# Two graph layers with typed convolution, experts, attention and slice attention

A Trainium2 kernel in raw Bass, and a series of changes to it. Each change is traced through the code, then its result is given.

Five engine programs run side by side: the sync queue loads weights and stores the output, GPSIMD runs its own program, and the tensor, scalar and vector engines compute on 625 nodes held as five chunks of 128 rows. Every product goes to the single PSUM tensor `PS` of eight banks of 512 fp32 columns, seen as `R.banks` by bank or as `R.flat` by column. The scalar and vector engines copy or reduce the results into SBUF buffers, whose offsets `layout` assigns and reuses from phase to phase. Many products use a high and a low part of each operand and three matmuls for near-fp32 accuracy. Ordering between engines rests on named semaphores: producers increment them on completion, and consumers wait for counts, many of them derived from a loop index.

## The inputs

The reference program's inputs, by name, type and shape:

~~~text
x: float32 [625, 256]
src: int32 [20625]
dst: int32 [20625]
edge_type_8: int32 [20625]
L0_gnn_W1: float32 [8, 256, 256]
L0_gnn_self_w1: float32 [256, 256]
L0_gnn_b1: float32 [256]
L0_gnn_W2: float32 [8, 256, 256]
L0_gnn_self_w2: float32 [256, 256]
L0_gnn_b2: float32 [256]
L0_ffn_Wg: float32 [8, 256]
L0_ffn_bg: float32 [8]
L0_ffn_W1: float32 [8, 1024, 256]
L0_ffn_b1: float32 [8, 1024]
L0_ffn_W2: float32 [8, 256, 1024]
L0_ffn_b2: float32 [8, 256]
L1_gnn_W: float32 [256, 256]
L1_gnn_a_src: float32 [4, 64]
L1_gnn_a_dst: float32 [4, 64]
L1_ffn_W_fx: float32 [256, 512]
L1_ffn_b_fx: float32 [512]
L1_ffn_W_x: float32 [256, 512]
L1_ffn_b_x: float32 [512]
L1_ffn_W_slice: float32 [64, 64]
L1_ffn_b_slice: float32 [64]
L1_ffn_W_q: float32 [64, 64]
L1_ffn_W_k: float32 [64, 64]
L1_ffn_W_v: float32 [64, 64]
L1_ffn_W_out: float32 [512, 256]
L1_ffn_b_out: float32 [256]
L1_ffn_temperature: float32 [1, 8, 1, 1]
~~~

## The kernel

This version passes the check below. Parts that the changes do not touch are left out, as marked.

~~~python
from collections import namedtuple
from contextlib import ExitStack
import concourse.bass as bass
from concourse import mybir
P = 128
F32 = mybir.dt.float32
F32R = mybir.dt.float32r
F16 = mybir.dt.float16
BF16 = mybir.dt.bfloat16
I32 = mybir.dt.int32
U32 = mybir.dt.uint32
ALU = mybir.AluOpType
ACT = mybir.ActivationFunctionType
AX = mybir.AxisListType
NODES, DIM, EDGES, TYPES = 625, 256, 20625, 8
CH = -(-NODES // P)
NP = CH * P
LAST = NODES - (CH - 1) * P
KD = DIM // P
HALF = NP // 2
TILES = 3
GE = TILES * P
GROUPS = -(-EDGES // GE)
FULL_ROWS = EDGES // GE
REST = EDGES - FULL_ROWS * GE
WIN = 16
KEYS = TYPES * WIN
WINDOWS = NP // WIN
OUTSIDE = 5000
EXPERTS, HID = 8, 1024
HB = HID // P
HRING = 4
HEADS1, HD1 = 4, 64
HEADS2, HD2, SLICES = 8, 64, 64
INNER = HEADS2 * HD2
IB = INNER // P
LN_EPS = 1e-5
NEG = -1e30
class Place:
    pass
def layout(nc):
    at = Place()
    at.pos = -(-nc.sbuf_base // 64) * 64
    size = {F32: 4, F32R: 4, F16: 2, BF16: 2, I32: 4, U32: 4}
    def put(name, shape, dt):
        n = size[dt]
        for s in shape[1:]:
            n *= s
        t = nc.alloc_sbuf_tensor_at(name, shape, dt, offset=at.pos)
        at.pos += -(-n // 64) * 64
        return t
    T = Place()
    T.X = put("X", [P, CH, DIM], F32)
    T.xn = put("xn", [P, CH, DIM], F32)
    T.xTh = put("xTh", [P, KD, NP], F32R)
    T.xTl = put("xTl", [P, KD, NP], F32R)
    T.stats = put("stats", [P, CH, 6], F32)
    T.mv = put("mv", [P, CH, 2], F32)
    T.std = put("std", [P, CH], F32)
    T.rstd = put("rstd", [P, CH], F32)
    T.eps = put("eps", [P, 1], F32)
    T.ident = put("ident", [P, P], F32)
    shared = at.pos
    T.A = put("A", [P, CH, TYPES, NP], F16)
    T.wh0 = put("wh0", [P, TYPES + 1, KD, DIM], F32R)
    T.wl0 = put("wl0", [P, TYPES + 1, KD, DIM], F32R)
    after_w0 = at.pos
    T.wh1 = put("wh1", [P, TYPES + 1, KD, DIM], F32R)
    T.wl1 = put("wl1", [P, TYPES + 1, KD, DIM], F32R)
    T.raw = put("raw", [P, TYPES + 1, KD, DIM], F32)
    T.xp = put("xp", [P, 3, CH, DIM], BF16)
    T.xr = put("xr", [P, CH, DIM], F32)
    T.b_bc = put("b_bc", [P, 2, DIM], F32)
    over = at.pos
    T.ei = put("ei", [GROUPS, 3, GE], I32)
    T.ef = put("ef", [GROUPS, 4, GE], F32)
    T.dvalid = T.ef[:, 3, :]
    T.dlim = put("dlim", [GROUPS, 4], F32)
    T.eT = put("eT", [P, 4, TILES, GROUPS], F32)
# ... lines 80 to 89 left out
    T.fits = put("fits", [1, 1], I32)
    end1 = at.pos
    at.pos = over
    T.yh = put("yh", [P, 2, NP], F32R)
    T.yl = put("yl", [P, 2, NP], F32R)
    T.C = put("C", [P, CH, NP], F32)
    end1 = max(end1, at.pos)
    assert end1 <= nc.sbuf_usable_end, end1
    c_pos = over + 2 * 2 * NP * 4
    at.pos = shared
    T.ewh0 = put("ewh0", [P, 2 * HID + HB * DIM], F32R)
    assert at.pos <= after_w0
    at.pos = shared + 2 * CH * TYPES * NP
    T.stg = put("stg", [P, 2, 2 * HID + HB * DIM], F32)
    assert at.pos <= after_w0
    T.ewl0 = put("ewl0", [P, 2 * HID + HB * DIM], F32R)
    T.ewh1 = put("ewh1", [P, 2 * HID + HB * DIM], F32R)
    T.ewl1 = put("ewl1", [P, 2 * HID + HB * DIM], F32R)
    assert at.pos <= over
    at.pos = shared + 16384
    T.ht = put("ht", [P, HRING, NP], F32)
    T.hh = put("hh", [P, HRING, NP], F32R)
    T.hl = put("hl", [P, HRING, NP], F32R)
    T.b1 = put("b1", [P, EXPERTS * HB], F32)
    T.b2 = put("b2", [EXPERTS, DIM], F32)
    assert at.pos <= shared + 2 * CH * TYPES * NP
    at.pos = c_pos + CH * NP * 4
    T.wg = put("wg", [P, 1, KD, EXPERTS], F32)
    T.bg = put("bg", [P, EXPERTS], F32)
# ... lines 119 to 126 left out
    T.combT = put("combT", [EXPERTS, NP], F32)
    assert at.pos <= nc.sbuf_usable_end, at.pos
    at.pos = shared
    T.w3 = put("w3", [P, KD, DIM], F32)
    T.w3h = put("w3h", [P, KD, DIM], F32R)
# ... lines 132 to 152 left out
    T.o3 = put("o3", [P, CH, HD1], F32)
    assert at.pos <= c_pos, (at.pos, c_pos)
    T.wfx = put("wfx", [P, KD, INNER], F32)
    T.wfxh = put("wfxh", [P, KD, INNER], F32R)
# ... lines 157 to 168 left out
    T.ones = put("ones", [P, HD2], F32)
    assert at.pos <= c_pos, (at.pos, c_pos)
    at.pos = shared
    T.fx = put("fx", [P, CH, INNER], F32)
    T.xm = put("xm", [P, IB, NP], F32)
    T.lg = put("lg", [P, CH, INNER], F32)
    T.sm = put("sm", [P, 4, CH * HEADS2], F32)
    T.sw = put("sw", [P, CH, INNER], F32)
    T.swT = put("swT", [P, IB, NP], F32)
    T.nrm = put("nrm", [HD2, 2, INNER], F32)
    T.tok = put("tok", [HD2, INNER], F32)
    T.qk = put("qk", [HD2, 2, INNER], F32)
    T.v = put("v", [SLICES, INNER], F32)
    T.at = put("at", [SLICES, 3, INNER], F32)
    T.ats = put("ats", [SLICES, 3, HEADS2], F32)
    T.atT = put("atT", [SLICES, INNER], F32)
    T.osT = put("osT", [HD2, INNER], F32)
    T.M = put("M", [P, IB, DIM], F32)
    T.bounds = (at.pos,)
    return T
SEMAPHORES = """
x_zero x_in ei_set e_in b_in raw_in raw_free w_ready const_ready a_zero
ln_stats ln_aggr ln_std ln_rstd ln_out
tr_done xTh_ready xTl_ready
ef_ready ef_step eT_done eT_ready base_done base_step base_ready
oh_ready counts_done staged added key_step w16_step A_built
xp_step xr_step xp_ready y_done yh_ready yl_ready out_done acc_read layer_step c_step C_built
stg0_in stg1_in ewh_ready ewl_ready experts_done
gate_in gate_const gate_mm gate_step gate_exp comb_ready combT_done combT_ready b2_done b2_added eb_in
h_done ht_ready hh_ready hl_ready h_used yacc_done yacc_added
w3_in w3_ready asrc_ready hp_done hp_ready hpT_done hpT_ready es_done es_ready ed_step
ct_done ct_ready negm_ready mes_step m_ready t_ready lk_ready ex_ready pr_ready pT_done pT_ready agg_done
o3_step x3_ready
w4_in wfx_ready wx_ready w4_const fx_done fx_ready xm_done xm_ready temp_step lg_done lg_step sm_exp sw_ready
swT_done swT_ready tok_done tok_step tok_ready qkv_done qkv_ready al_done al_step al_exp at_ready
atT_done atT_ready osT_done osT_ready M_done M_ready out4_done y_ready stored
""".split()
def program(nc, D, out):
    T = layout(nc)
    with ExitStack() as ctx:
        S = namedtuple("Semaphores", SEMAPHORES)(*[ctx.enter_context(nc.semaphore(n)) for n in SEMAPHORES])
        PS = ctx.enter_context(nc.psum_tensor("PS", [P, 8, 512], F32))
        block = ctx.enter_context(nc.Block())
        R = Place()
        R.banks = PS
        R.flat = PS[:, :, :].rearrange("p b n -> p (b n)")
        @block.sync
        def _(sp):
            load_everything(sp, nc, S, T, D, out)
        @block.gpsimd
        def _(pool):
            pool_program(pool, nc, S, T)
        @block.scalar
        def _(act):
            act_program(act, nc, S, T, R)
        @block.tensor
        def _(pe):
            pe_program(pe, nc, S, T, R)
        @block.vector
        def _(dve):
            dve_program(dve, nc, S, T, R)
def chunks(t, c):
    return P if c < CH - 1 else LAST
def load_everything(sp, nc, S, T, D, out):
    full = (CH - 1) * P
    sp.wait_ge(S.x_zero, 1)
    sp.dma_start(T.X[:, 0:CH - 1, :], D.x[0:full, :].rearrange("(c p) d -> p c d", p=P)).then_inc(S.x_in, 16)
    sp.dma_start(T.X[0:LAST, CH - 1, :], D.x[full:NODES, :]).then_inc(S.x_in, 16)
    sp.wait_ge(S.ei_set, 1)
    for n, e in enumerate((D.dst, D.edge_type_8, D.src)):
        sp.dma_start(T.ei[0:FULL_ROWS, n, :], e[0:FULL_ROWS * GE].rearrange("(g e) -> g e", e=GE)).then_inc(S.e_in, 16)
        sp.dma_start(T.ei[FULL_ROWS:FULL_ROWS + 1, n, 0:REST],
                     e[FULL_ROWS * GE:EDGES].rearrange("(g e) -> g e", g=1)).then_inc(S.e_in, 16)
    for n, (w, self_w, b) in enumerate(((D.L0_gnn_W1, D.L0_gnn_self_w1, D.L0_gnn_b1),
                                        (D.L0_gnn_W2, D.L0_gnn_self_w2, D.L0_gnn_b2))):
        if n:
            sp.wait_ge(S.raw_free, 1)
        for k in range(KD):
            sp.dma_start(T.raw[:, 0:TYPES, k, :],
                         w[:, k * P:(k + 1) * P, :].rearrange("r p o -> p r o")).then_inc(S.raw_in, 16)
        sp.dma_start(T.raw[:, TYPES, :, :], self_w.rearrange("(k p) o -> p k o", p=P)).then_inc(S.raw_in, 16)
        sp.dma_start(T.b_bc[:, n, :], b.partition_broadcast(P)).then_inc(S.b_in, 16)
    sp.wait_ge(S.A_built, 1)
    sp.dma_start(T.wg[:, 0, :, :], D.wgT.rearrange("(k p) e -> p k e", p=P)).then_inc(S.gate_in, 16)
    sp.dma_start(T.bg[:, :], D.L0_ffn_bg.partition_broadcast(P)).then_inc(S.gate_in, 16)
    def expert(e):
        s = e % 2
        arrived = (S.stg0_in, S.stg1_in)[s]
        sp.dma_start(T.stg[:, s, 0:2 * HID].rearrange("p (k h) -> p k h", k=KD),
                     D.w1T[e].rearrange("(k p) h -> p k h", p=P)).then_inc(arrived, 16)
        sp.dma_start(T.stg[:, s, 2 * HID:].rearrange("p (b o) -> p b o", b=HB),
                     D.w2T[e].rearrange("(b p) o -> p b o", p=P)).then_inc(arrived, 16)
    sp.wait_ge(S.out_done, 2 + 2 * TYPES)
    expert(0)
    expert(1)
    sp.wait_ge(S.y_done, 4 * TYPES)
    sp.wait_ge(S.C_built, 1)
    sp.dma_start(T.b1[:, :], D.b1T).then_inc(S.eb_in, 16)
    sp.dma_start(T.b2[:, :], D.L0_ffn_b2).then_inc(S.eb_in, 16)
    for e in range(2, EXPERTS):
        sp.wait_ge(S.ewl_ready, e - 1)
        expert(e)
    sp.wait_ge(S.experts_done, 1)
    sp.dma_start(T.w3[:, :, :], D.L1_gnn_W.rearrange("(k p) o -> p k o", p=P)).then_inc(S.w3_in, 16)
    sp.dma_start(T.adst[:, :], D.adst.partition_broadcast(P)).then_inc(S.w3_in, 16)
    sp.dma_start(T.asrc[:, :], D.asrcT).then_inc(S.w3_in, 16)
    sp.dma_start(T.wfx[:, :, :], D.L1_ffn_W_fx.rearrange("(k p) o -> p k o", p=P)).then_inc(S.w4_in, 16)
    sp.dma_start(T.wx[:, :, :], D.L1_ffn_W_x.rearrange("(k p) o -> p k o", p=P)).then_inc(S.w4_in, 16)
    sp.dma_start(T.wo[:, :, :], D.L1_ffn_W_out.rearrange("(h c) o -> c h o", c=HD2)).then_inc(S.w4_in, 16)
    for n, w in enumerate((D.L1_ffn_W_q, D.L1_ffn_W_k, D.L1_ffn_W_v)):
        sp.dma_start(T.wqkv[:, n, :], w).then_inc(S.w4_in, 16)
    sp.dma_start(T.bfx[:, :], D.L1_ffn_b_fx.partition_broadcast(P)).then_inc(S.w4_in, 16)
    sp.dma_start(T.bx[:, :], D.bxT).then_inc(S.w4_in, 16)
    sp.dma_start(T.bsl[:, :], D.L1_ffn_b_slice.partition_broadcast(P)).then_inc(S.w4_in, 16)
    sp.dma_start(T.bout[:, :], D.L1_ffn_b_out.partition_broadcast(P)).then_inc(S.w4_in, 16)
    sp.dma_start(T.temp[:, 0, :], D.temp.partition_broadcast(P)).then_inc(S.w4_in, 16)
    sp.wait_ge(S.w4_const, 1)
    for n in range(2):
        sp.dma_start(T.wsl[n * HD2:(n + 1) * HD2, n * HD2:(n + 1) * HD2], D.L1_ffn_W_slice).then_inc(S.w4_in, 16)
    sp.wait_ge(S.y_ready, CH)
    sp.dma_start(out[0:full, :].rearrange("(c p) d -> p c d", p=P), T.X[:, 0:CH - 1, :]).then_inc(S.stored, 16)
    sp.dma_start(out[full:NODES, :], T.X[0:LAST, CH - 1, :]).then_inc(S.stored, 16)
    sp.wait_ge(S.stored, 32)
W4_LOADS = 16 * 13
# ... lines 293 to 339 left out
def act_program(act, nc, S, T, R):
    A = nc.scalar
    def ln(n):
        if n == 0:
            act.wait_ge(S.const_ready, 1)
        act.wait_ge(S.ln_aggr, CH * (n + 1))
        A.activation(T.std[:, :], T.mv[:, :, 1], ACT.Sqrt, bias=T.eps[:, 0:1]).then_inc(S.ln_std, 1)
    def xT(n):
        act.wait_ge(S.tr_done, n + 1)
        A.activation(T.xTh[:, :, :].rearrange("p k n -> p (k n)"), R.flat[:, 0:KD * NP], ACT.Copy).then_inc(S.xTh_ready, 1)
    def split3(n):
        for part in range(3):
            if part == 0:
                act.wait_ge(S.ln_out if n == 0 else S.layer_step, CH if n == 0 else 2)
                src = T.xn
            else:
                act.wait_ge(S.xr_step, 2 * n + part)
                src = T.xr
            A.activation(T.xp[:, part, :, :], src[:, :, :], ACT.Copy).then_inc(S.xp_step, 1)
    def stage_counts(g0):
        with act.Fori(0, GROUPS // 2) as i:
            for b in range(2):
                act.wait_ge(S.counts_done, g0 + i * 2 + b + 3)
                act.wait_ge(S.added, g0 + i * 2 + b + 1)
                A.activation(T.add[:, b, :], R.flat[:, 1024 * b:1024 * b + CH * KEYS], ACT.Copy).then_inc(S.staged, 1)
    def layer(n):
        j0 = 2 * TYPES * n
        with act.Fori(0, TYPES) as r:
            for k in range(KD):
                act.wait_ge(S.y_done, r * 2 + (j0 + k + 1))
                act.wait_ge(S.out_done, r * 2 + (j0 + k + 1))
                A.activation(T.yh[:, k, :].rearrange("p (h n) -> p h n", h=2),
                             R.banks[:, 2 * k:2 * k + 2, 0:HALF], ACT.Copy).then_inc(S.yh_ready, 1)
    ln(0)
    xT(0)
# ... lines 375 to 380 left out
    with act.Else():
        with act.Fori(0, WINDOWS) as w:
            stage_counts(w * GROUPS)
    layer(0)
# ... lines 385 to 413 left out
    for k in range(KD):
        A.activation(T.hpT[:, k, :].rearrange("p (h n) -> p h n", h=2),
                     R.banks[:, 2 * k:2 * k + 2, 0:HALF], ACT.Copy).then_inc(S.hpT_ready, 1)
    for h in range(HEADS1):
        b = h % 2
        act.wait_ge(S.es_done, h + 1)
        A.activation(T.es[:, h, :].rearrange("p (h n) -> p h n", h=2),
                     R.banks[:, 2 * b:2 * b + 2, 0:HALF], ACT.Copy).then_inc(S.es_ready, 1)
    for c in range(CH):
        act.wait_ge(S.ct_done, c + 1)
        A.activation(T.CT[:, c, :], R.flat[:, 2048 + 1024 * (c % 2):2048 + 1024 * (c % 2) + NP],
                     ACT.Copy).then_inc(S.ct_ready, 1)
    def probs_T(j):
        act.wait_ge(S.pT_done, j + 1)
        if j >= 2:
            act.wait_ge(S.agg_done, j - 1)
        A.activation(T.pT[:, j % 2, :], R.flat[:, 1024 * (j % 2):1024 * (j % 2) + NP], ACT.Copy).then_inc(S.pT_ready, 1)
# ... lines 431 to 461 left out
    act.wait_ge(S.swT_done, 1)
    A.activation(T.swT[:, :, :].rearrange("p b n -> p (b n)"), R.flat[:, 1024:1024 + IB * NP], ACT.Copy).then_inc(S.swT_ready, 1)
    act.wait_ge(S.M_done, 1)
    A.activation(T.M[:, :, :].rearrange("p b n -> p (b n)"), R.flat[:, 0:IB * DIM], ACT.Copy).then_inc(S.M_ready, 1)
def pe_program(pe, nc, S, T, R):
    def mm3(o, lh, ll, rh, rl, start, stop, **kw):
        nc.tensor.matmul(o, lh, rh, start=start, stop=False, **kw)
        nc.tensor.matmul(o, lh, rl, start=False, stop=False, **kw)
        return nc.tensor.matmul(o, ll, rh, start=False, stop=stop, **kw)
    def transpose_x(n):
# ... lines 472 to 480 left out
        for k in range(KD):
            for c in range(CH):
                o = (k * CH + c) * P
                mm = nc.tensor.transpose(R.flat[:, o:o + P], T.xn[:, c, k * P:(k + 1) * P], T.ident[:, :])
        mm.then_inc(S.tr_done, 1)
    def edges():
        pe.wait_ge(S.ef_ready, 1)
        for n in range(4):
            for j in range(TILES):
                o = 2048 + (0 if n < 3 else 512) + ((n % 3) * TILES + j) * GROUPS
                mm = nc.tensor.transpose(R.flat[:, o:o + GROUPS], T.ef[:, n, j * P:(j + 1) * P],
                                         T.ident[0:GROUPS, 0:GROUPS])
        mm.then_inc(S.eT_done, 1)
        for n in range(2):
            o = 3072 + n * GROUPS
            mm = nc.tensor.transpose(R.flat[0:1, o:o + GROUPS], T.dlim[:, n:n + 1], T.ident[0:GROUPS, 0:GROUPS])
        mm.then_inc(S.base_done, 1)
    def counts(g0):
        with pe.Fori(0, GROUPS // 2) as i:
            for b in range(2):
                pe.wait_ge(S.oh_ready, g0 + i * 2 + b + 1)
                pe.wait_ge(S.staged, g0 + i * 2 + b + 1)
                for c in range(CH):
                    for j in range(TILES):
                        o = 1024 * b + c * KEYS
                        mm = nc.tensor.matmul(R.flat[:, o:o + KEYS], T.oh[:, b, j, c * P:(c + 1) * P],
                                              T.ko[:, b, j, :], start=(j == 0), stop=(j == TILES - 1))
                mm.then_inc(S.counts_done, 1)
    def layer(n):
        wh, wl = ((T.wh0, T.wl0), (T.wh1, T.wl1))[n]
        j0 = 2 * TYPES * n
        def acc(c):
            return R.flat[:, 2048 + c * DIM:2048 + (c + 1) * DIM]
        pe.wait_ge(S.w_ready, 2 * n + 2)
        pe.wait_ge(S.xTl_ready, n + 1)
        pe.wait_ge(S.xTh_ready, n + 1)
        for c in range(CH):
            for k in range(KD):
                x = slice(c * P, (c + 1) * P)
                mm3(acc(c), T.xTh[:, k, x], T.xTl[:, k, x], wh[:, TYPES, k, :], wl[:, TYPES, k, :],
                    start=(k == 0 and c % 2 == 0), stop=False, skip_group_check=True)
        pe.wait_ge(S.xp_step, 3 * (n + 1))
        def aggregate(r, k, j):
            pe.wait_ge(S.yl_ready, j + 1)
            for half in range(2):
                for c in range(CH):
                    for part in range(3):
                        mm = nc.tensor.matmul(
                            R.banks[:, 2 * k + half, 0:HALF], T.xp[:, part, c, k * P:(k + 1) * P],
                            (T.A[:, c, r, half * HALF:(half + 1) * HALF] if type(r) is int else
                             T.A[:, c, bass.ds(r, 1), half * HALF:(half + 1) * HALF].rearrange("p a n -> p (a n)")),
                            start=(c == 0 and part == 0), stop=(c == CH - 1 and part == 2))
            mm.then_inc(S.y_done, 1)
        def product(r, k, j, last=False):
            pe.wait_ge(S.yl_ready, j + 3)
            for c in range(CH):
                x = slice(c * P, (c + 1) * P)
                if type(r) is int:
                    h, l = wh[:, r, k, :], wl[:, r, k, :]
                else:
                    h = wh[:, bass.ds(r, 1), k, :].rearrange("p a n -> p (a n)")
                    l = wl[:, bass.ds(r, 1), k, :].rearrange("p a n -> p (a n)")
                mm = mm3(acc(c), T.yh[:, k, x], T.yl[:, k, x], h, l, start=False, stop=last, skip_group_check=True)
            mm.then_inc(S.out_done, 1)
        aggregate(0, 0, j0)
        with pe.Fori(0, TYPES - 1) as r:
            aggregate(r, 1, r * 2 + (j0 + 1))
            product(r, 0, r * 2 + j0)
# ... lines 549 to 557 left out
    fits = pe.value_load(T.fits[0:1, 0:1], min_val=0, max_val=1)
    nc.tensor.sem_inc(S.counts_done, 2)
    with pe.If(fits == 1):
        counts(0)
    with pe.Else():
        with pe.Fori(0, WINDOWS) as w:
            counts(w * GROUPS)
    nc.tensor.sem_inc(S.out_done, 2)
    pe.wait_ge(S.A_built, 1)
    layer(0)
# ... lines 568 to 574 left out
    for c in range(CH):
        for k in range(KD):
            x = slice(c * P, (c + 1) * P)
            for a in (T.xTh, T.xTl):
                mm = nc.tensor.matmul(R.flat[:, 2048 + c * EXPERTS:2048 + (c + 1) * EXPERTS],
                                      a[:, k, x].bitcast(F32), T.wg[:, 0, k, :],
                                      start=(k == 0 and a is T.xTh), stop=(k == KD - 1 and a is T.xTl))
    mm.then_inc(S.gate_mm, 1)
    pe.wait_ge(S.comb_ready, 1)
    for c in range(CH):
        mm = nc.tensor.transpose(R.flat[0:EXPERTS, 1536 + c * P:1536 + (c + 1) * P], T.comb[:, c, :], T.ident[:, :])
    mm.then_inc(S.combT_done, 1)
    pe.wait_ge(S.combT_ready, 1)
    pe.wait_ge(S.eb_in, 32)
    def yacc(c):
        return R.flat[:, 2048 + c * DIM:2048 + (c + 1) * DIM]
    for c in range(CH):
        mm = nc.tensor.matmul(yacc(c), T.combT[:, c * P:(c + 1) * P], T.b2[:, :], start=True, stop=True)
    mm.then_inc(S.b2_done, 1)
    pe.wait_ge(S.b2_added, 1)
    nc.tensor.sem_inc(S.h_used, HB)
    def hidden(wh, wl, hb, j):
        b = hb % 2
        pe.wait_ge(S.ht_ready, j + 1)
        for half in range(2):
            for k in range(KD):
                w = slice(k * HID + hb * P, k * HID + (hb + 1) * P)
                n = slice(half * HALF, (half + 1) * HALF)
                mm = mm3(R.banks[:, 2 * b + half, 0:HALF], wh[:, w], wl[:, w], T.xTh[:, k, n], T.xTl[:, k, n],
                         start=(k == 0), stop=(k == KD - 1))
        mm.then_inc(S.h_done, 1)
    def outputs(wh, wl, hb, j, e):
        pe.wait_ge(S.hl_ready, j + HRING + 1)
        if hb == 0:
            pe.wait_ge(S.yacc_added, e + 1)
        w = slice(2 * HID + hb * DIM, 2 * HID + (hb + 1) * DIM)
        for c in range(CH):
            x = slice(c * P, (c + 1) * P)
            mm = mm3(yacc(c), T.hh[:, hb % HRING, x], T.hl[:, hb % HRING, x], wh[:, w], wl[:, w],
                     start=(hb == 0 and c % 2 == 0), stop=(hb == HB - 1), skip_group_check=True)
        mm.then_inc(S.h_used, 1)
    LAG = 2
    sets = ((T.ewh0, T.ewl0), (T.ewh1, T.ewl1))
    def experts(i, first):
        for n in range(2 * HB):
            s, hb = divmod(n, HB)
            if hb == 0:
                pe.wait_ge(S.ewl_ready, i * 2 + s + 1)
            hidden(*sets[s], hb, i * (2 * HB) + n)
            if n >= LAG or not first:
                m = n - LAG
                s2, hb2 = divmod(m % (2 * HB), HB)
                outputs(*sets[s2], hb2, i * (2 * HB) + m, i * 2 + (s2 if m >= 0 else s2 - 2))
    pe.wait_ge(S.xTl_ready, 3)
    experts(0, True)
    with pe.Fori(1, EXPERTS // 2) as i:
        experts(i, False)
    for m in range(EXPERTS * HB - LAG, EXPERTS * HB):
        outputs(*sets[1], m % HB, m, EXPERTS - 1)
# ... lines 634 to 637 left out
    for f in range(KD):
        for half in range(2):
            n = slice(half * HALF, (half + 1) * HALF)
            for k in range(KD):
                w = slice(f * P, (f + 1) * P)
                mm = mm3(R.banks[:, 2 * f + half, 0:HALF], T.w3h[:, k, w], T.w3l[:, k, w],
                         T.xTh[:, k, n], T.xTl[:, k, n], start=(k == 0), stop=(k == KD - 1))
    mm.then_inc(S.hpT_done, 1)
    for c in range(CH):
        x = slice(c * P, (c + 1) * P)
        for k in range(KD):
            mm = mm3(R.flat[:, 2048 + c * DIM:2048 + (c + 1) * DIM], T.xTh[:, k, x], T.xTl[:, k, x],
                     T.w3h[:, k, :], T.w3l[:, k, :], start=(k == 0), stop=(k == KD - 1))
    mm.then_inc(S.hp_done, 1)
    pe.wait_ge(S.asrc_ready, 1)
    pe.wait_ge(S.hpT_ready, 2)
    for h in range(HEADS1):
        k, o = divmod(h * HD1, P)
        b = h % 2
        if h >= 2:
            pe.wait_ge(S.es_ready, h - 1)
        for half in range(2):
            mm = nc.tensor.matmul(R.banks[:, 2 * b + half, 0:HALF], T.asrc_bc[o:o + HD1, k, :],
                                  T.hpT[o:o + HD1, k, half * HALF:(half + 1) * HALF], start=True, stop=True)
        mm.then_inc(S.es_done, 1)
    pe.wait_ge(S.hp_ready, 1)
    for c in range(CH):
        if c >= 2:
            pe.wait_ge(S.ct_ready, c - 1)
        for s in range(CH):
            o = 2048 + 1024 * (c % 2) + s * P
            mm = nc.tensor.transpose(R.flat[:, o:o + P], T.C[:, s, c * P:(c + 1) * P], T.ident[:, :])
        mm.then_inc(S.ct_done, 1)
    def turn(j):
        pe.wait_ge(S.pr_ready, j + 1)
        if j >= 2:
            pe.wait_ge(S.pT_ready, j - 1)
        for s in range(CH):
            o = 1024 * (j % 2) + s * P
            mm = nc.tensor.transpose(R.flat[:, o:o + P], T.pr[:, j % 2, s * P:(s + 1) * P], T.ident[:, :])
        mm.then_inc(S.pT_done, 1)
    def gather(j):
        h, c = divmod(j, CH)
        pe.wait_ge(S.pT_ready, j + 1)
        if c == 0 and h >= 2:
            pe.wait_ge(S.x3_ready, h - 1)
        o = 2048 + 512 * (h % 2) + c * (HD1 + 1)
        for s in range(CH):
            mm = nc.tensor.matmul(R.flat[:, o:o + HD1 + 1], T.pT[:, j % 2, s * P:(s + 1) * P], T.hp[:, s, h, :],
                                  start=(s == 0), stop=(s == CH - 1))
        mm.then_inc(S.agg_done, 1)
    pe.wait_ge(S.es_ready, HEADS1)
    pe.wait_ge(S.ct_ready, CH)
    for j in range(HEADS1 * CH):
        turn(j)
        if j >= 1:
            gather(j - 1)
    gather(HEADS1 * CH - 1)
    transpose_x(4)
    pe.wait_ge(S.xTh_ready, 5)
    pe.wait_ge(S.xTl_ready, 5)
    pe.wait_ge(S.wx_ready, 2)
    pe.wait_ge(S.w4_in, W4_LOADS)
    for b in range(IB):
        if b >= 2:
            pe.wait_ge(S.xm_ready, b - 1)
        for half in range(2):
            n = slice(half * HALF, (half + 1) * HALF)
            for k in range(KD):
                w = slice(b * P, (b + 1) * P)
                mm = mm3(R.banks[:, 2 * (b % 2) + half, 0:HALF], T.wxh[:, k, w], T.wxl[:, k, w],
                         T.xTh[:, k, n], T.xTl[:, k, n], start=(k == 0), stop=(k == KD - 1))
        mm.then_inc(S.xm_done, 1)
    pe.wait_ge(S.wfx_ready, 2)
    for c in range(CH):
        if c >= 2:
            pe.wait_ge(S.fx_ready, c - 1)
        x = slice(c * P, (c + 1) * P)
        for k in range(KD):
            mm = mm3(R.banks[:, 4 + c % 2, :], T.xTh[:, k, x], T.xTl[:, k, x], T.wfxh[:, k, :], T.wfxl[:, k, :],
                     start=(k == 0), stop=(k == KD - 1))
        mm.then_inc(S.fx_done, 1)
    pe.wait_ge(S.xm_ready, IB)
    for c in range(CH):
        if c >= 2:
            pe.wait_ge(S.lg_step, 4 * (c - 2) + 1)
        for b in range(IB):
            mm = nc.tensor.matmul(R.banks[:, 6 + c % 2, b * P:(b + 1) * P], T.xm[:, b, c * P:(c + 1) * P],
                                  T.wsl[:, :], start=True, stop=True)
        mm.then_inc(S.lg_done, 1)
# ... lines 728 to 730 left out
    for c in range(CH):
        k = chunks(T, c)
        nc.tensor.matmul(R.flat[0:HD2, 512:1024], T.ones[0:k, :], T.sw[0:k, c, :], start=(c == 0), stop=(c == CH - 1))
    for h in range(HEADS2):
        w = slice(h * HD2, (h + 1) * HD2)
        for c in range(CH):
            k = chunks(T, c)
            mm = nc.tensor.matmul(R.flat[0:HD2, w], T.fx[0:k, c, w], T.sw[0:k, c, w], start=(c == 0), stop=(c == CH - 1))
    mm.then_inc(S.tok_done, 1)
    pe.wait_ge(S.tok_ready, 1)
    for n in range(2):
        nc.tensor.matmul(R.flat[0:HD2, 1024 + 512 * n:1536 + 512 * n], T.wqkv[:, n, :], T.tok[:, :], start=True, stop=True)
    for h in range(HEADS2):
        w = slice(h * HD2, (h + 1) * HD2)
        mm = nc.tensor.matmul(R.flat[0:SLICES, 2048 + h * HD2:2048 + (h + 1) * HD2], T.tok[:, w], T.wqkv[:, 2, :],
                              start=True, stop=True)
    mm.then_inc(S.qkv_done, 1)
    pe.wait_ge(S.qkv_ready, 2)
    for h in range(HEADS2):
        w = slice(h * SLICES, (h + 1) * SLICES)
        mm = nc.tensor.matmul(R.flat[0:SLICES, 2560 + h * SLICES:2560 + (h + 1) * SLICES], T.qk[:, 0, w], T.qk[:, 1, w],
                              start=True, stop=True)
    mm.then_inc(S.al_done, 1)
    pe.wait_ge(S.at_ready, 1)
    for h in range(HEADS2):
        w = slice(h * SLICES, (h + 1) * SLICES)
        mm = nc.tensor.transpose(R.flat[0:SLICES, w], T.at[:, 2, w], T.ident[0:SLICES, 0:SLICES])
    mm.then_inc(S.atT_done, 1)
    pe.wait_ge(S.atT_ready, 1)
    for h in range(HEADS2):
        w = slice(h * HD2, (h + 1) * HD2)
        mm = nc.tensor.matmul(R.flat[0:HD2, 512 + h * SLICES:512 + (h + 1) * SLICES], T.v[:, w], T.atT[:, w],
                              start=True, stop=True)
    mm.then_inc(S.osT_done, 1)
    for b in range(IB):
        for c in range(CH):
            o = 1024 + (b * CH + c) * P
            mm = nc.tensor.transpose(R.flat[:, o:o + P], T.sw[:, c, b * P:(b + 1) * P], T.ident[:, :])
    mm.then_inc(S.swT_done, 1)
    pe.wait_ge(S.osT_ready, 1)
    for h in range(HEADS2):
        b, o = divmod(h * SLICES, P)
        mm = nc.tensor.matmul(R.flat[o:o + SLICES, b * DIM:(b + 1) * DIM], T.osT[:, h * SLICES:(h + 1) * SLICES],
                              T.wo[:, h, :], start=True, stop=True)
    mm.then_inc(S.M_done, 1)
    pe.wait_ge(S.M_ready, 1)
    pe.wait_ge(S.swT_ready, 1)
    for c in range(CH):
        for b in range(IB):
            mm = nc.tensor.matmul(R.banks[:, 2 + c, 0:DIM], T.swT[:, b, c * P:(c + 1) * P],
                                  T.M[:, b, :], start=(b == 0), stop=(b == IB - 1))
        mm.then_inc(S.out4_done, 1)
def dve_program(dve, nc, S, T, R):
    V = nc.vector
    def ln(n):
        for c in range(CH):
            V.bn_stats(T.stats[:, c, :], T.X[:, c, :]).then_inc(S.ln_stats, 1)
        for c in range(CH):
            dve.wait_ge(S.ln_stats, CH * n + c + 1)
            V.bn_aggr(T.mv[:, c, :], T.stats[:, c, :]).then_inc(S.ln_aggr, 1)
        dve.wait_ge(S.ln_std, n + 1)
        V.reciprocal(T.rstd[:, :], T.std[:, :]).then_inc(S.ln_rstd, 1)
        dve.wait_ge(S.ln_rstd, n + 1)
        for c in range(CH):
            V.tensor_scalar(T.xn[:, c, :], T.X[:, c, :], T.mv[:, c, 0:1], T.rstd[:, c:c + 1],
                            ALU.subtract, ALU.mult).then_inc(S.ln_out, 1)
    def xT(n):
        dve.wait_ge(S.xTh_ready, n + 1)
        V.tensor_tensor(T.xTl[:, :, :].rearrange("p k n -> p (k n)"), R.flat[:, 0:KD * NP],
                        T.xTh[:, :, :].rearrange("p k n -> p (k n)").bitcast(F32), ALU.subtract).then_inc(S.xTl_ready, 1)
    def split3(n):
        dve.wait_ge(S.xp_step, 3 * n + 1)
        V.tensor_tensor(T.xr[:, :, :], T.xn[:, :, :], T.xp[:, 0, :, :], ALU.subtract).then_inc(S.xr_step, 1)
        dve.wait_ge(S.xp_step, 3 * n + 2)
        dve.wait_ge(S.xr_step, 2 * n + 1)
        V.tensor_tensor(T.xr[:, :, :], T.xr[:, :, :], T.xp[:, 1, :, :], ALU.subtract).then_inc(S.xr_step, 1)
    def edges():
# ... lines 808 to 833 left out
    def counts(key, g0, base_of):
        def one_hot(g, b):
            dve.wait_ge(S.counts_done, g + g0 + 1)
            for j in range(TILES):
                V.tensor_scalar(T.oh[:, b, j, :], T.iota[:, :],
                                T.eT[:, 2, j, bass.ds(g, 1)], None, ALU.is_equal)
            for j in range(TILES):
                ins = V.tensor_scalar(T.ko[:, b, j, :], T.kiota[:, :], key[:, j, bass.ds(g, 1)], None, ALU.is_equal)
            ins.then_inc(S.oh_ready, 1)
        def add(g, b, base):
            dve.wait_ge(S.staged, g + g0 + 3)
            dve.wait_ge(S.added, g + g0 + 2)
            at = T.A[:, :, :, bass.ds(base, WIN)]
            V.tensor_tensor(at, at, T.add[:, b, :].rearrange("p (c r d) -> p c r d", c=CH, r=TYPES),
                            ALU.add).then_inc(S.added, 1)
        one_hot(0, 0)
        with dve.Fori(0, GROUPS // 2 - 1) as i:
            bases = [base_of(i * 2 + b) for b in range(2)]
            one_hot(i * 2 + 1, 1)
# ... lines 853 to 876 left out
    def layer(n):
        j0 = 2 * TYPES * n
        with dve.Fori(0, TYPES) as r:
            for k in range(KD):
                dve.wait_ge(S.yh_ready, r * 2 + (j0 + k + 1))
                dve.wait_ge(S.out_done, r * 2 + (j0 + k + 1))
                V.tensor_tensor(T.yl[:, k, :].rearrange("p (h n) -> p h n", h=2), R.banks[:, 2 * k:2 * k + 2, 0:HALF],
                                T.yh[:, k, :].rearrange("p (h n) -> p h n", h=2).bitcast(F32),
                                ALU.subtract).then_inc(S.yl_ready, 1)
# ... lines 886 to 909 left out
    with dve.If(fits == 1):
        counts(T.eT[:, 3, :, :], 0,
               lambda g: dve.value_load(T.bases[0:1, bass.ds(g, 1)], min_val=0, max_val=NODES - 1))
        dve.wait_ge(S.added, GROUPS + 2)
    with dve.Else():
        V.memset(T.w16[:, :], 0.0).then_inc(S.w16_step, 1)
        with dve.Fori(0, WINDOWS) as w:
            window_keys(w)
            counts(T.kgen[:, 3, :].rearrange("p (t g) -> p t g", t=TILES), w * GROUPS, lambda g: w * WIN)
# ... lines 919 to 961 left out
    def take_sums(e):
        dve.wait_ge(S.h_used, e * HB + 2 * HB)
        for c in range(CH):
            ins = V.scalar_tensor_tensor(T.X[:, c, :], R.flat[:, 2048 + c * DIM:2048 + (c + 1) * DIM],
                                         T.comb[:, c, bass.ds(e, 1)], T.X[:, c, :], ALU.mult, ALU.add)
        ins.then_inc(S.yacc_added, 1)
    LAG = 2
# ... lines 969 to 985 left out
    experts(0, True)
    with dve.Fori(1, EXPERTS // 2) as i:
        experts(i, False)
    dve.wait_ge(S.yacc_added, EXPERTS)
    take_sums(EXPERTS - 1)
# ... lines 991 to 1011 left out
    for c in range(CH):
        dve.wait_ge(S.ct_ready, c + 1)
        V.tensor_scalar(T.negm[:, c, :], T.CT[:, c, :], 0.0, NEG,
                        ALU.is_equal, ALU.mult).then_inc(S.negm_ready, 1)
    n = 0
    for h in range(HEADS1):
        dve.wait_ge(S.es_ready, h + 1)
        for c in range(CH):
            dve.wait_ge(S.negm_ready, c + 1)
            if n >= 2:
                dve.wait_ge(S.mes_step, n - 1)
# ... lines 1023 to 1032 left out
    def scores(j):
        h, c = divmod(j, CH)
        b = j % 2
        if j >= 2:
            dve.wait_ge(S.lk_ready, j - 1)
        V.tensor_scalar(T.t[:, b, :], T.es[:, h, :], T.mes[:, c, h:h + 1], T.ed[:, c, h:h + 1],
                        ALU.min, ALU.add).then_inc(S.t_ready, 1)
        dve.wait_ge(S.t_ready, j + 1)
        if j >= 2:
            dve.wait_ge(S.ex_ready, j - 1)
        V.scalar_tensor_tensor(T.lk[:, b, :], T.t[:, b, :], 0.2, T.t[:, b, :], ALU.mult, ALU.max).then_inc(S.lk_ready, 1)
    def weights(j):
        h, c = divmod(j, CH)
        dve.wait_ge(S.ex_ready, j + 1)
        if j >= 2:
            dve.wait_ge(S.pT_done, j - 1)
        V.tensor_tensor(T.pr[:, j % 2, :], T.ex[:, j % 2, :], T.CT[:, c, :], ALU.mult).then_inc(S.pr_ready, 1)
# ... lines 1050 to 1081 left out
    for c in range(CH):
        dve.wait_ge(S.fx_done, c + 1)
        V.tensor_tensor(T.fx[:, c, :], R.banks[:, 4 + c % 2, :], T.bfx[:, :], ALU.add).then_inc(S.fx_ready, 1)
    def per_head(t):
        return t.rearrange("p (h g) -> p h g", h=HEADS2)
    def over_slices(t, rows=P):
        return t.unsqueeze(2).to_broadcast([rows, HEADS2, SLICES])
    for c in range(CH):
        lg = per_head(T.lg[:, c, :])
        hs = slice(c * HEADS2, (c + 1) * HEADS2)
        dve.wait_ge(S.lg_done, c + 1)
        V.tensor_tensor(lg, per_head(R.banks[:, 6 + c % 2, :]),
                        T.bsl[:, :].unsqueeze(1).to_broadcast([P, HEADS2, SLICES]), ALU.add).then_inc(S.lg_step, 1)
        dve.wait_ge(S.lg_step, 4 * c + 1)
# ... lines 1096 to 1106 left out
        V.reciprocal(T.sm[:, 2, hs], T.sm[:, 1, hs]).then_inc(S.tok_step, 1)
        dve.wait_ge(S.tok_step, 2 * c + 2)
        V.tensor_tensor(sw, sw, over_slices(T.sm[:, 2, hs]), ALU.mult).then_inc(S.sw_ready, 1)
    n = 2 * CH
    dve.wait_ge(S.tok_done, 1)
    V.tensor_scalar(T.nrm[:, 0, :], R.flat[0:HD2, 512:1024], 1e-5, None, ALU.add).then_inc(S.tok_step, 1)
    dve.wait_ge(S.tok_step, n + 1)
    V.reciprocal(T.nrm[:, 1, :], T.nrm[:, 0, :]).then_inc(S.tok_step, 1)
    dve.wait_ge(S.tok_step, n + 2)
    V.tensor_tensor(T.tok[:, :], R.flat[0:HD2, 0:512], T.nrm[:, 1, :], ALU.mult).then_inc(S.tok_ready, 1)
    dve.wait_ge(S.al_done, 1)
    al = per_head(R.flat[0:SLICES, 2560:2560 + INNER])
    V.tensor_reduce(T.ats[:, 0, :], al, AX.X, ALU.max).then_inc(S.al_step, 1)
    dve.wait_ge(S.al_step, 1)
    V.tensor_tensor(per_head(T.at[:, 0, :]), al, over_slices(T.ats[:, 0, :], SLICES), ALU.subtract).then_inc(S.al_step, 1)
    dve.wait_ge(S.al_exp, 1)
    V.tensor_reduce(T.ats[:, 1, :], per_head(T.at[:, 1, :]), AX.X, ALU.add).then_inc(S.al_step, 1)
    dve.wait_ge(S.al_step, 3)
    V.reciprocal(T.ats[:, 2, :], T.ats[:, 1, :]).then_inc(S.al_step, 1)
    dve.wait_ge(S.al_step, 4)
    V.tensor_tensor(per_head(T.at[:, 2, :]), per_head(T.at[:, 1, :]), over_slices(T.ats[:, 2, :], SLICES),
                    ALU.mult).then_inc(S.at_ready, 1)
    for c in range(CH):
        V.tensor_tensor(T.X[:, c, :], T.X[:, c, :], T.bout[:, :], ALU.add).then_inc(S.o3_step, 1)
    dve.wait_ge(S.o3_step, 3 * HEADS1 + CH)
    for c in range(CH):
        dve.wait_ge(S.out4_done, c + 1)
        V.tensor_tensor(T.X[:, c, :], T.X[:, c, :], R.banks[:, 2 + c, 0:DIM],
                        ALU.add).then_inc(S.y_ready, 1)
FIT_BELOW = WIN
NAMES = ["x", "src", "dst", "edge_type_8", "L0_gnn_W1", "L0_gnn_self_w1", "L0_gnn_b1", "L0_gnn_W2", "L0_gnn_self_w2",
         "L0_gnn_b2", "L0_ffn_bg", "L0_ffn_b2", "L1_gnn_W", "L1_ffn_W_fx", "L1_ffn_b_fx", "L1_ffn_W_x",
         "L1_ffn_W_slice", "L1_ffn_b_slice", "L1_ffn_W_q", "L1_ffn_W_k", "L1_ffn_W_v", "L1_ffn_W_out", "L1_ffn_b_out"]
def laid_out(inputs):
    import numpy as np
    a = {n: np.asarray(inputs[n]) for n in NAMES}
    a["wgT"] = np.asarray(inputs["L0_ffn_Wg"]).T
    a["w1T"] = np.asarray(inputs["L0_ffn_W1"]).transpose(0, 2, 1)
    a["w2T"] = np.asarray(inputs["L0_ffn_W2"]).transpose(0, 2, 1)
    a["b1T"] = np.asarray(inputs["L0_ffn_b1"]).reshape(EXPERTS * HB, P).T
    a["asrcT"] = np.asarray(inputs["L1_gnn_a_src"]).reshape(KD, P).T
    a["adst"] = np.asarray(inputs["L1_gnn_a_dst"]).reshape(-1)
    a["bxT"] = np.asarray(inputs["L1_ffn_b_x"]).reshape(IB, P).T
    a["temp"] = np.asarray(inputs["L1_ffn_temperature"]).reshape(-1)
    return {n: np.ascontiguousarray(v) for n, v in a.items()}
def kernel(**inputs):
    import concourse.bacc as bacc
    from concourse.bass_utils import run_bass_kernel_spmd
    arrays = laid_out(inputs)
    nc = bacc.Bacc("TRN2", target_bir_lowering=False, num_devices=1)
    D = namedtuple("Inputs", arrays)(*[
        nc.dram_tensor(f"in_{n}", v.shape, mybir.dt.from_np(v.dtype), kind="ExternalInput").ap()
        for n, v in arrays.items()])
    out = nc.dram_tensor("out_0", (NODES, DIM), F32, kind="ExternalOutput").ap()
    program(nc, D, out)
    r = run_bass_kernel_spmd(nc, [{f"in_{n}": v for n, v in arrays.items()}], core_ids=[0])
    return r.results[0]["out_0"]
~~~

## The check

Each version is built for the chip and then run in the instruction-level simulator with its race detector on. The run must end, and the outputs must be finite and agree with the reference within bounds. A version can fail by a data race (a PSUM bank conflict among them), a semaphore race, a deadlock, NaN or inf, wrong values, a read of memory that it has not written, or a refusal by the build. The simulator fills memory that was never written with NaN and refuses most reads of bytes that still belong to an earlier tile.

## Change 1, to the kernel above

This one passes the check and is taken as given; some later changes start from it.

~~~diff
--- before.py
+++ after.py
@@ -1,5 +1,5 @@
-from collections import namedtuple
 from contextlib import ExitStack
+from types import SimpleNamespace
 import concourse.bass as bass
 from concourse import mybir
 P = 128
@@ -36,11 +36,8 @@
 IB = INNER // P
 LN_EPS = 1e-5
 NEG = -1e30
-class Place:
-    pass
 def layout(nc):
-    at = Place()
-    at.pos = -(-nc.sbuf_base // 64) * 64
+    at = SimpleNamespace(pos=-(-nc.sbuf_base // 64) * 64)
     size = {F32: 4, F32R: 4, F16: 2, BF16: 2, I32: 4, U32: 4}
     def put(name, shape, dt):
         n = size[dt]
@@ -49,7 +46,7 @@
         t = nc.alloc_sbuf_tensor_at(name, shape, dt, offset=at.pos)
         at.pos += -(-n // 64) * 64
         return t
-    T = Place()
+    T = SimpleNamespace()
     T.X = put("X", [P, CH, DIM], F32)
     T.xn = put("xn", [P, CH, DIM], F32)
     T.xTh = put("xTh", [P, KD, NP], F32R)
@@ -206,12 +203,13 @@
 def program(nc, D, out):
     T = layout(nc)
     with ExitStack() as ctx:
-        S = namedtuple("Semaphores", SEMAPHORES)(*[ctx.enter_context(nc.semaphore(n)) for n in SEMAPHORES])
+        S = SimpleNamespace(**{n: ctx.enter_context(nc.semaphore(n)) for n in SEMAPHORES})
         PS = ctx.enter_context(nc.psum_tensor("PS", [P, 8, 512], F32))
         block = ctx.enter_context(nc.Block())
-        R = Place()
-        R.banks = PS
-        R.flat = PS[:, :, :].rearrange("p b n -> p (b n)")
+        R = SimpleNamespace(
+            flat=PS[:, :, :].rearrange("p b n -> p (b n)"),
+            banks=PS,
+        )
         @block.sync
         def _(sp):
             load_everything(sp, nc, S, T, D, out)
@@ -1149,15 +1147,17 @@
     a["bxT"] = np.asarray(inputs["L1_ffn_b_x"]).reshape(IB, P).T
     a["temp"] = np.asarray(inputs["L1_ffn_temperature"]).reshape(-1)
     return {n: np.ascontiguousarray(v) for n, v in a.items()}
+def build(arrays):
+    import concourse.bacc as bacc
+    nc = bacc.Bacc("TRN2", target_bir_lowering=False, num_devices=1)
+    D = SimpleNamespace(**{n: nc.dram_tensor(f"in_{n}", v.shape, mybir.dt.from_np(v.dtype), kind="ExternalInput").ap()
+                           for n, v in arrays.items()})
+    out = nc.dram_tensor("out_0", (NODES, DIM), F32, kind="ExternalOutput").ap()
+    program(nc, D, out)
+    return nc
 def kernel(**inputs):
-    import concourse.bacc as bacc
     from concourse.bass_utils import run_bass_kernel_spmd
     arrays = laid_out(inputs)
-    nc = bacc.Bacc("TRN2", target_bir_lowering=False, num_devices=1)
-    D = namedtuple("Inputs", arrays)(*[
-        nc.dram_tensor(f"in_{n}", v.shape, mybir.dt.from_np(v.dtype), kind="ExternalInput").ap()
-        for n, v in arrays.items()])
-    out = nc.dram_tensor("out_0", (NODES, DIM), F32, kind="ExternalOutput").ap()
-    program(nc, D, out)
+    nc = build(arrays)
     r = run_bass_kernel_spmd(nc, [{f"in_{n}": v for n, v in arrays.items()}], core_ids=[0])
     return r.results[0]["out_0"]
~~~

## Change 2, on top of change 1

~~~diff
--- before.py
+++ after.py
@@ -662,6 +662,7 @@
     for c in range(CH):
         if c >= 2:
             pe.wait_ge(S.ct_ready, c - 1)
+            pe.wait_ge(S.negm_ready, c - 1)
         for s in range(CH):
             o = 2048 + 1024 * (c % 2) + s * P
             mm = nc.tensor.transpose(R.flat[:, o:o + P], T.C[:, s, c * P:(c + 1) * P], T.ident[:, :])
@@ -686,6 +687,7 @@
         mm.then_inc(S.agg_done, 1)
     pe.wait_ge(S.es_ready, HEADS1)
     pe.wait_ge(S.ct_ready, CH)
+    pe.wait_ge(S.negm_ready, CH)
     for j in range(HEADS1 * CH):
         turn(j)
         if j >= 1:
~~~

The change adds two kinds of wait on `negm_ready` to `pe_program`, one inside the loop that transposes `T.C` and one before the `turn` and `gather` loop. Two things are to be checked: whether `dve_program` can raise `negm_ready` to `c - 1` from transposes the tensor engine has already issued, and whether `negm_ready` reaches `CH` without any work that follows the second wait.

Iteration c of the loop that fills `T.negm` runs `dve.wait_ge(S.ct_ready, c + 1)` and then one `V.tensor_scalar` that increments `negm_ready`. `ct_ready` rises once per copy into `T.CT[:, c, :]`, behind `act.wait_ge(S.ct_done, c + 1)`, and `ct_done` rises once per chunk of five transposes. At c = 2, 3 and 4 the new wait asks for 1, 2 and 3 increments. These need chunks 0 to c − 2, while the tensor engine has already issued chunks 0 to c − 1. The scalar copies wait on `ct_done`, and the copies into `T.es` ahead of them wait on `es_done`, from matmuls issued before these transposes, so no circle forms.

The second wait asks for 5. It stands after `pe.wait_ge(S.ct_ready, CH)`, so every `ct_ready` count that the five vector iterations ask for is present, and nothing from `turn` or `gather` enters. Besides, `turn(0)` begins with `pe.wait_ge(S.pr_ready, j + 1)`. `pr_ready` is raised in `weights`, which is defined after the loop that runs `dve.wait_ge(S.negm_ready, c + 1)` up to c = 4. `turn(0)` therefore already depended on all five increments, and no buffer or count is altered.

Verdict: it passes the check.

Result: the version passed the check.

## Change 3, on top of change 1

~~~diff
--- before.py
+++ after.py
@@ -1129,7 +1129,7 @@
     dve.wait_ge(S.o3_step, 3 * HEADS1 + CH)
     for c in range(CH):
         dve.wait_ge(S.out4_done, c + 1)
-        V.tensor_tensor(T.X[:, c, :], T.X[:, c, :], R.banks[:, 2 + c, 0:DIM],
+        V.tensor_tensor(T.X[:, c, :], T.X[:, c, :], R.flat[:, 1024 + c * DIM:1024 + (c + 1) * DIM],
                         ALU.add).then_inc(S.y_ready, 1)
 FIT_BELOW = WIN
 NAMES = ["x", "src", "dst", "edge_type_8", "L0_gnn_W1", "L0_gnn_self_w1", "L0_gnn_b1", "L0_gnn_W2", "L0_gnn_self_w2",
~~~

The change makes the final additions into `T.X` in `dve_program` read PSUM through `R.flat` from column 1024, spaced by `DIM`, in place of `R.banks[:, 2 + c, 0:DIM]`. Two things are to be checked: whether no matmul writes a PSUM bank while an addition reads it, and whether the columns read for each `c` hold the product that `out4_done` announces for that `c`.

The final matmuls for c write `R.banks[:, 2 + c, 0:DIM]`, banks 2 to 6, and the last of each four increments `out4_done`. The additions for c = 0 to 4 now read columns 1024 + 256c: banks 2, 2, 3, 3 and 4. Banks 2, 3 and 4 are written for c = 0, 1 and 2, and the readers wait for `out4_done` c + 1. The Trainium skill's page on TensorE states that matmuls complete in program order, so each bank's writes have ended before its reads, and later matmuls use other banks. This place holds.

For c = 0 the columns 1024–1279 are right. For c = 1 the product lies at 1536–1791, but 1280–1535 are read. These were last written by the transposes of `T.sw` at `1024 + (b * CH + c) * P`, numbers 2 and 3. The Trainium skill's page on PSUM says that a first matmul clears bits and leaves unwritten data in place, so rows 128–255 receive old slice weights. For c = 2 the product of c = 1 is added, for c = 3 old transposes again, and for c = 4 the product of c = 2. Four of the five chunks of `T.X` are wrong.

Verdict: it gives wrong values.

Result: the version gave wrong values.

~~~text
output 0 (625, 256): relative error 3.531e-01 (under 2e-2 is asked for); farthest at (193, 183): -5.214636325836182 for -89.67536163330078
~~~

## Change 4, to the kernel above

~~~diff
--- before.py
+++ after.py
@@ -688,6 +688,7 @@
         mm.then_inc(S.agg_done, 1)
     pe.wait_ge(S.es_ready, HEADS1)
     pe.wait_ge(S.ct_ready, CH)
+    pe.wait_ge(S.negm_ready, CH)
     for j in range(HEADS1 * CH):
         turn(j)
         if j >= 1:
~~~

The change adds one wait in `pe_program`, for `negm_ready` to reach `CH`, before the loop that calls `turn` and `gather`. Two things are to be checked: whether `dve_program` makes all `CH` increments of `negm_ready` without needing anything the tensor engine issues after the wait, and whether the PSUM columns that `turn` and `gather` first overwrite have been read by then.

Five `V.tensor_scalar` instructions fill `T.negm[:, c, :]`, each incrementing `negm_ready` after `dve.wait_ge(S.ct_ready, c + 1)`. `CH` is 5, and `pe.wait_ge(S.ct_ready, CH)` directly precedes the new wait, so the counts they ask for are present. The wait also asks for nothing beyond what follows it: `turn(0)` opens with `pe.wait_ge(S.pr_ready, j + 1)`. `pr_ready` is raised in `weights`, defined after the vector loop that waits for `negm_ready` up to 5. The five increments thus already had to occur with the tensor engine standing here, and none needs `turn` or `gather`.

`turn(0)` and `turn(1)` write columns 0–639 and 1024–1663, in banks 0 to 3. Those banks held the products for `T.es`, two banks per head with the pairs alternating; `pe.wait_ge(S.es_ready, HEADS1)` asks for all four copies. `gather` for head 0 writes 5 × 65 = 325 columns from 2048, inside the range 2048–2687 of the transposes for even c. Their readers are the copies into `T.CT`, all five counted by `ct_ready`. Each region has been read before it is overwritten.

Verdict: it passes the check.

Result: the version passed the check.
